# A change to a kernel

A Trainium2 kernel in raw Bass. Each change is traced through the code before it is run; then its result is given, and at the end why.

## The inputs

From the reference program:

~~~python
kernel_name = 'mk_adj_resnorm_d2_adj_r2_c49436'
_drawn_inputs = setup_inputs
def setup_inputs(seed: int=0):
    np.random.seed(seed)
    _w = jnp.asarray
    def _rec_inputs():
        import jax
        import jax.numpy as jnp
        _gk = jax.random.key(seed)
        x = -0.0005207 + 1.001 * jax.random.normal(jax.random.fold_in(_gk, 1), (4096, 128), jnp.float32)
        _w = (1.0 + jnp.arange(4096, dtype=jnp.float32)) ** (-0.5)
        _w = _w / _w.mean()
        _pij = jnp.clip(0.000488281 * _w[:, None] * _w[None, :], 0.0, 1.0)
        _a = jax.random.uniform(jax.random.fold_in(_gk, 2), (4096, 4096)) < _pij
        adj = _a.astype(jnp.int32)
        return (x, adj)
    x, adj = _rec_inputs()
    def _L0_gnn_setup():
        import jax, jax.numpy as jnp
        import numpy as np
        THETA = 0.5
        ALPHA = 0.2
        NEG_INF = -9000000000000000.0
        key = jax.random.key(seed)
        k1, k2, k3, k4, k5 = jax.random.split(key, 5)
        N, F_IN, F_OUT = (4096, 128, 128)
        h = jax.random.normal(k1, (N, F_IN), dtype=jnp.float32)
        adj = jax.random.randint(k2, (N, N), 0, 2, dtype=jnp.int32)
        cv_values = jax.random.uniform(k3, (N,), dtype=jnp.float32)
        g = 1.414
        bw = g * np.sqrt(6.0 / (F_IN + F_OUT))
        W = jax.random.uniform(k4, (F_IN, F_OUT), dtype=jnp.float32, minval=-bw, maxval=bw)
        ba = g * np.sqrt(6.0 / (2 * F_OUT + 1))
        a = jax.random.uniform(k5, (2 * F_OUT, 1), dtype=jnp.float32, minval=-ba, maxval=ba)
        return {'h': h, 'adj': adj, 'cv_values': cv_values, 'W': W, 'a': a}
    _L0_gnn_all = _L0_gnn_setup()
    _L0_gnn_in = {k: v for k, v in _L0_gnn_all.items() if k in ('cv_values', 'W', 'a')}
    del _L0_gnn_all
    def _L1_gnn_setup():
        import jax, jax.numpy as jnp
        import numpy as np
        N, D, H = (4096, 128, 128)
        KEEP_RATIO = 0.5
        TEMP = 1.0
        COS_EPS = 0.0001
        NEG = -9000000000000000.0
        def _cos_normalize(x):
            n = jnp.linalg.norm(x, axis=-1, keepdims=True)
            return x / jnp.maximum(n, COS_EPS)
        key = jax.random.key(seed)
        k1, k2, k3, k4 = jax.random.split(key, 4)
        features = jax.random.normal(k1, (N, D), dtype=jnp.float32)
        adj = jax.random.randint(k2, (N, N), 0, 2, dtype=jnp.int32)
        Wq = jax.random.normal(k3, (H, D), dtype=jnp.float32) * 0.001
        Wk = jax.random.normal(k4, (H, D), dtype=jnp.float32) * 0.001
        return {'features': features, 'adj': adj, 'Wq': Wq, 'Wk': Wk}
    _L1_gnn_all = _L1_gnn_setup()
    _L1_gnn_in = {k: v for k, v in _L1_gnn_all.items() if k in ('Wq', 'Wk')}
    del _L1_gnn_all
    return {'x': x, 'adj': adj, 'L0_gnn_cv_values': _L0_gnn_in['cv_values'], 'L0_gnn_W': _L0_gnn_in['W'], 'L0_gnn_a': _L0_gnn_in['a'], 'L1_gnn_Wq': _L1_gnn_in['Wq'], 'L1_gnn_Wk': _L1_gnn_in['Wk']}
def setup_inputs(seed=0):
    import zlib
    import numpy as np
    out = dict(_drawn_inputs(seed))
    spreads = {}
    factors = {}
    for name, (base, spread) in spreads.items():
        noise = np.random.default_rng([zlib.crc32(name.encode()), seed]).standard_normal(out[name].shape)
        drawn = base * np.exp(spread * noise) if base else spread * noise
        out[name] = jnp.asarray(drawn.astype(out[name].dtype))
    for name, factor in factors.items():
        out[name] = (out[name] * factor).astype(out[name].dtype)
    return out
~~~

## The kernel

This version passes the check below. Parts that the changes do not touch are left out, as marked.

~~~python
import concourse.bass as bass
from concourse import mybir
from contextlib import ExitStack
P = 128
ROWS = 512
SUBS = ROWS // P
CHUNK = 1024
THETA = 0.5
ALPHA = 0.2
NEG_INF = -9e15
EPS = 1e-5
COS_EPS = 1e-4
KEEP = 0.5
SPREAD = 60.0
EDGE = 255.0
QK_SCALE = 16.0
V_SCALE = 256.0
P_SHIFT = 5.0
LAG_0 = 3
LAG_1 = 2
NEWTON = 3
RSQRT_BITS = float(0x5F3759DF)
MASK_UP = 2.0 ** 64, 2.0 ** 63
MASK_STEP = 128.0
class Chain:
    def __init__(self, engine, sem, per):
        self.engine, self.sem, self.per, self.n, self.base = engine, sem, per, 0, 0
    def begin(self, turn):
        self.base, self.n = turn * self.per, 0
    def step(self, ins):
        ins.then_inc(self.sem, 1)
        self.n += 1
        assert self.n <= self.per
    def wait(self):
        self.engine.wait_ge(self.sem, self.base + self.n)
    def link(self, ins):
        self.step(ins)
        self.wait()
    def end(self):
        assert self.n == self.per, self.n
def build(nc, x, adj, cv, W, a, Wq, Wk, out, spread=SPREAD):
    fp32, fp16, i16, i32 = mybir.dt.float32, mybir.dt.float16, mybir.dt.int16, mybir.dt.int32
    u8 = mybir.dt.uint8
    ALU = mybir.AluOpType
    ACT = mybir.ActivationFunctionType
    AX = mybir.AxisListType.X
    N = x.shape[0]
    NT = N // P
    NB = N // ROWS
    QC = N // CHUNK
    UN = NT // 2
    UC = CHUNK // (2 * P)
    assert QC % 2 == 0 and NB % 2 == 0
    XG = NT // 4
    assert NB == 8
    def at(u):
        return u * UN // 16
    ctx = ExitStack()
    with ctx:
        def sb(name, shape, dt):
            return ctx.enter_context(nc.sbuf_tensor(name, shape, dt))
        def pb(name, shape, dt):
            return ctx.enter_context(nc.psum_tensor(name, shape, dt))
        def sem(name):
            return ctx.enter_context(nc.semaphore(name))
        XN = sb("x_rows", [P, NT, P], fp32)
        WH = sb("wh", [P, NT, P + 4], fp32)
        QK = sb("qk_t", [P, 4, N], fp16)
        VV = sb("v_parts", [P, 2, NT, P], fp16)
        RB = sb("r_rows", [P, N], fp32)
        STAGE = sb("stage", [P, 2, SUBS * CHUNK], i32)
        WORK = sb("work", [P, 6, 2 * ROWS], fp32)
        RN = sb("relu_more", [P, 2, 2 * ROWS], fp32)
        MK = sb("edges_out", [P, QC, UC * 2 * ROWS], u8)
        OS = sb("out_t", [P, ROWS], fp32)
        ON = sb("out_rows", [P, SUBS, P + 2], fp32)
        H = sb("h", [P, SUBS, P], fp32)
        MN = sb("h_neg", [P, SUBS, P], fp32)
        EX = sb("h_exp", [P, SUBS, P], fp32)
        Y = sb("y", [P, SUBS, P], fp32)
        X1T = sb("x1_t", [P, ROWS], fp32)
        QKR = sb("qk_rows", [P, 2 * SUBS, P], fp32)
        SQ = sb("squares", [P, 2 * SUBS, P], fp32)
        DG = sb("diagonal", [P, P], fp32)
        NR = sb("norms", [P, 3, 2 * SUBS], fp32)
        ident = sb("ident", [P, P], fp32)
        ident16 = sb("ident16", [P, P], fp16)
        ones = sb("ones", [P, P], fp32)
        WX = sb("w_ext", [P, P + 2], fp32)
        WT = sb("w_t", [P, 3, P], fp32)
        WL = sb("w_raw", [P, 2, P], fp32)
        A2 = sb("a_cols", [P, 2], fp32)
        WA1 = sb("wa1_wide", [P, P], fp32)
        SX = sb("x_sums", [P, XG + 1], fp32)
        SXW = sb("x_sum_wide", [P, P], fp32)
        MWH = sb("mean_wh", [P, P], fp32)
        BD = sb("col_factors", [P, 3, NT], fp32)
        G = sb("g_rows", [P, 2, NT], fp32)
        ST = sb("stats", [P, 5], fp32)
        ST5 = sb("stats_row", [5, 1], fp32)
        SD = sb("stats_diag", [5, 5], fp32)
        SG = sb("stats_all", [P, 5], fp32)
        FL = sb("flag_parts", [P, 4], fp32)
        SH = sb("shifts", [P, 3], fp32)
        SC = sb("exp_scales", [P, 4], fp32)
        FLAG = sb("flag", [P, 1], i32)
        PB = sb("p_shift", [P, 1], fp32)
        S4 = sb("small", [P, 4, SUBS], fp32)
        MV = sb("mean_var", [P, 3, SUBS], fp32)
        BS = sb("bn", [P, SUBS, 6], fp32)
        RS = sb("rstd", [P, 3, SUBS], fp32)
        XT = QK[:, 0:2, :].bitcast(fp32).rearrange("p a b -> p (a b)")
        T = pb("t_banks", [P, 2, 2, ROWS], fp32)
        X = pb("x_banks", [P, 4, ROWS], fp32)
        LOW = STAGE[:, :, :].bitcast(fp16).rearrange("p s (n w) -> p s n w", w=2)[:, :, :, 0]
        AT = T[:, :, :, :].bitcast(fp16).rearrange("p a b (h i) -> p (a b) h i", h=2)
        ML = STAGE[:, 0, :].bitcast(u8).rearrange("p (q n) -> p q n", q=QC)
        EDGES = nc.dram_tensor("edges_t", (NB * QC, P, UC * 2 * ROWS), u8, kind="Internal").ap()
        R = [WORK[:, 0, :], WORK[:, 1, :], RN[:, 0, :], RN[:, 1, :]]
        WM = WORK[:, 2:6, :]
        def tiles(ap):
            return ap.rearrange("p (c f) -> p c f", f=P)
        E0 = X[:, 3, :]
        QB = X[:, 2:4, :]
        ACC = X[:, 0:2, :].rearrange("p a (h n) -> p (a h) n", h=2)
        V0 = WH[:, :, 2:P + 3]
        F1 = [T[:, k // 2, k % 2, :] for k in range(4)] + [X[:, k, :] for k in range(4)]
        x_in = [sem(f"x_in{k}") for k in range(4)]
        w_in, a_in, cv_in = sem("w_in"), sem("a_in"), sem("cv_in")
        adj_in = [sem("adj_in0"), sem("adj_in1")]
        consts, id0 = sem("consts"), sem("id0")
        wt_psum, wt_ready, wa_psum, wa_ready = sem("wt_psum"), sem("wt_ready"), sem("wa_psum"), sem("wa_ready")
        xt_psum, xt_ready, wh_psum, wh_ready = sem("xt_psum"), sem("xt_ready"), sem("wh_psum"), sem("wh_ready")
        stats_ready, stats_psum, stats_diag = sem("stats_ready"), sem("stats_psum"), sem("stats_diag")
        stats_all, shifts_ready = sem("stats_all"), sem("shifts_ready")
        bd_ready, nb_ready, g_ready = sem("bd_ready"), sem("nb_ready"), sem("g_ready")
        f1_psum, r_ready = sem("f1_psum"), sem("r_ready")
        sx_part, sx_chain, sx_ready, mean_psum = sem("sx_part"), sem("sx_chain"), sem("sx_ready"), sem("mean_psum")
# ... lines 139 to 141 left out
        sp_seen = sem("sp_seen")
        mask_out = [sem(f"mask_out{q}") for q in range(QC)]
        mask_in = [sem(f"mask_in{q}") for q in range(QC)]
        w_ready, pv_done = sem("w_ready"), sem("pv_done")
        class Finish:
            def __init__(self, tag):
                self.os_ready = sem(f"os_ready{tag}")
                self.h_split = sem(f"h_split{tag}")
                self.ex_ready = sem(f"ex_ready{tag}")
                self.x1_ready = sem(f"x1_ready{tag}")
                self.x1t_psum = sem(f"x1t_psum{tag}")
                self.x1t_ready = sem(f"x1t_ready{tag}")
                self.qk_psum = sem(f"qk_psum{tag}")
                self.sq_ready = sem(f"sq_ready{tag}")
                self.normed = sem(f"normed{tag}")
                self.qkt_psum = sem(f"qkt_psum{tag}")
                self.qkt_seen = sem(f"qkt_seen{tag}")
                self.qk_high = sem(f"qk_high{tag}")
                self.qk_done = sem(f"qk_done{tag}")
                self.chain = sem(f"finish_chain{tag}")
                self.qk_chain = sem(f"qk_chain{tag}")
        fin, gen = Finish(""), Finish("_wide")
        def steps(part, n):
            for _ in range(n):
                next(part, None)
        def whole(part):
            for _ in part:
                pass
        def fin_act_exp(act, f, e):
            act.wait_ge(f.h_split, e + 1)
            nc.scalar.activation(EX[:, :, :], MN[:, :, :], ACT.Exp).then_inc(f.ex_ready, 1)
        def fin_act_x1t(act, f, e):
            act.wait_ge(f.x1t_psum, e + 1)
            nc.scalar.copy(X1T[:, :], E0).then_inc(f.x1t_ready, 1)
            nc.scalar.copy(XN[:, bass.ds(e * SUBS, SUBS), :], Y[:, :, :])
            nc.scalar.activation(VV[:, 0, bass.ds(e * SUBS, SUBS), 0:P - 1], Y[:, :, 0:P - 1], ACT.Copy, scale=V_SCALE)
        def fin_act_squares(act, f, e):
            act.wait_ge(f.qk_psum, e + 1)
            rows = QB.rearrange("p a n -> p (a n)")
            nc.scalar.copy(QKR[:, :, :].rearrange("p c f -> p (c f)"), rows)
            nc.scalar.activation(SQ[:, :, :].rearrange("p c f -> p (c f)"), rows, ACT.Square).then_inc(f.sq_ready, 1)
        def fin_act_high(act, f, e):
            act.wait_ge(f.qkt_psum, e + 1)
            act.sem_inc(f.qkt_seen, 1)
            nc.scalar.copy(QK[:, 0:4:2, bass.ds(e * ROWS, ROWS)], QB).then_inc(f.qk_high, 1)
        def fin_pe_x1t(pe, f, e):
            pe.wait_ge(f.x1_ready, e + 1)
            for c in range(SUBS):
                last = nc.tensor.transpose(E0[:, c * P:(c + 1) * P], Y[:, c, :], ident[:, :])
            last.then_inc(f.x1t_psum, 1)
        def fin_pe_qk(pe, f, e):
            pe.wait_ge(f.x1t_ready, e + 1)
            for c in range(SUBS):
                last = nc.tensor.matmul(QB[:, c // 2, c % 2 * 2 * P:(c % 2 + 1) * 2 * P],
                                        X1T[:, c * P:(c + 1) * P], WT[:, 1:3, :].rearrange("p k n -> p (k n)"),
                                        start=True, stop=True)
            last.then_inc(f.qk_psum, 1)
        def fin_pe_qkt(pe, f, e):
            pe.wait_ge(f.normed, e + 1)
            for c in range(SUBS):
                for w in range(2):
                    last = nc.tensor.transpose(QB[:, w, c * P:(c + 1) * P], QKR[:, 2 * c + w, :], ident[:, :])
            last.then_inc(f.qkt_psum, 1)
# ... lines 205 to 219 left out
        RSQRT_STEPS = 2 + 3 * NEWTON
        def rsqrt(ch, v, y, t):
            ch.step(nc.vector.tensor_scalar(t.bitcast(i32), v.bitcast(i32), 1, None, ALU.logical_shift_right))
            yield
            ch.wait()
            ch.step(nc.vector.tensor_scalar(y.bitcast(i32), t.bitcast(i32), -1.0, RSQRT_BITS, ALU.mult, ALU.add))
            for _ in range(NEWTON):
                yield
# ... lines 228 to 237 left out
        NORM_STEPS = 6 + RSQRT_STEPS
# ... lines 239 to 245 left out
            nc.vector.tensor_tensor(MV[:, 0, :], BS[:, :, 1], BS[:, :, 4], ALU.add)
            nc.vector.tensor_tensor(MV[:, 1, :], BS[:, :, 1], BS[:, :, 4], ALU.subtract)
            ch.step(nc.vector.tensor_tensor(MV[:, 2, :], BS[:, :, 2], BS[:, :, 5], ALU.add))
            yield
            ch.wait()
            nc.vector.tensor_scalar(MV[:, 0, :], MV[:, 0, :], 0.5, None, ALU.mult)
            ch.step(nc.vector.scalar_tensor_tensor(out=MV[:, 1, :], in0=MV[:, 1, :], scalar=P / 4, in1=MV[:, 1, :],
                                                   op0=ALU.mult, op1=ALU.mult))
            yield
            ch.wait()
            ch.step(nc.vector.tensor_tensor(MV[:, 1, :], MV[:, 1, :], MV[:, 2, :], ALU.add))
            yield
            ch.wait()
            ch.step(nc.vector.tensor_scalar(RS[:, 0, :], MV[:, 1, :], 1.0 / P, EPS, ALU.mult, ALU.add))
            yield
            ch.wait()
            yield from rsqrt(ch, RS[:, 0, :], RS[:, 1, :], RS[:, 2, :])
            for c in range(SUBS):
                last = nc.vector.tensor_scalar(Y[:, c, :], Y[:, c, :], MV[:, 0, c:c + 1], RS[:, 1, c:c + 1],
                                               ALU.subtract, ALU.mult)
            ch.step(last)
            yield
            ch.wait()
        QK_STEPS = 2 + RSQRT_STEPS
        def fin_dve_normed(dve, f, e, ch):
            ch.begin(e)
            dve.wait_ge(f.sq_ready, e + 1)
            ch.step(nc.vector.tensor_reduce(NR[:, 0, :], SQ[:, :, :], AX, ALU.add))
            nc.vector.scalar_tensor_tensor(out=VV[:, 1, bass.ds(e * SUBS, SUBS), 0:P - 1], in0=Y[:, :, 0:P - 1],
                                           scalar=V_SCALE, in1=VV[:, 0, bass.ds(e * SUBS, SUBS), 0:P - 1],
                                           op0=ALU.mult, op1=ALU.subtract)
            yield
            ch.wait()
            ch.step(nc.vector.tensor_scalar(NR[:, 0, :], NR[:, 0, :], COS_EPS * COS_EPS, None, ALU.max))
            yield
            ch.wait()
            yield from rsqrt(ch, NR[:, 0, :], NR[:, 1, :], NR[:, 2, :])
            for k in range(2 * SUBS):
                last = nc.vector.tensor_scalar(QKR[:, k, :], QKR[:, k, :], NR[:, 1, k:k + 1], QK_SCALE,
                                               ALU.mult, ALU.mult)
            last.then_inc(f.normed, 1)
            ch.end()
        def fin_dve_low(dve, f, e):
            dve.wait_ge(f.qk_high, e + 1)
            nc.vector.tensor_tensor(QK[:, 1:4:2, bass.ds(e * ROWS, ROWS)], QB,
                                    QK[:, 0:4:2, bass.ds(e * ROWS, ROWS)], ALU.subtract).then_inc(f.qk_done, 1)
            yield
        dve_chain = sem("dve_chain")
        def load_edges(sp, b, q):
            sp.dma_start(ML[:, q, :], EDGES[bass.ds(b * QC + q, 1), :, :].rearrange("a p n -> p (a n)"))\
                .then_inc(mask_in[q], 16)
        h_chain = sem("h_chain")
        with nc.Block() as block:
            @block.sync
            def _(sp):
                sp.dma_start(WX[:, 2:P + 2], W).then_inc(w_in, 16)
                sp.dma_start(WL[:, 0, :], Wq).then_inc(w_in, 16)
                sp.dma_start(WL[:, 1, :], Wk).then_inc(w_in, 16)
                for k in range(4):
                    t = slice(k * NT // 4, (k + 1) * NT // 4)
                    sp.dma_start(XN[:, t, :], x.rearrange("(t p) f -> p t f", p=P)[:, t, :]).then_inc(x_in[k], 16)
                    if k == 0:
                        with nc.allow_non_contiguous_dma(reason="two short vectors, once"):
                            sp.dma_start(A2[:, :], a.rearrange("(k p) o -> p (k o)", p=P)).then_inc(a_in, 16)
                            sp.dma_start(G[:, 0, :], cv.rearrange("(t p) -> p t", p=P)).then_inc(cv_in, 16)
                def load(b, q):
                    src = adj[bass.ds(b * ROWS, ROWS), q * CHUNK:(q + 1) * CHUNK]
                    sp.dma_start(STAGE[:, q % 2, :].rearrange("p (c j) -> p c j", j=CHUNK),
                                 src.rearrange("(c p) j -> p c j", p=P)).then_inc(adj_in[q % 2], 16)
                def keep_edges(b, q):
                    sp.wait_ge(mask_ready, (b * QC + q + 1) * UC)
                    sp.sem_inc(sp_seen, 1)
                    sp.dma_start(EDGES[bass.ds(b * QC + q, 1), :, :].rearrange("a p n -> p (a n)"), MK[:, q, :])\
                        .then_inc(mask_out[q], 16)
                def chunks(b, first):
                    for q in range(QC):
                        if not (first and q < 2):
                            sp.wait_ge(t_ready, (b * QC + q - 1) * UC)
                        load(b, q)
                        if q == QC - 1:
                            keep_edges(b, 0)
                        elif not first:
                            keep_edges(b - 1, q + 1)
                chunks(0, True)
                with sp.Fori(1, NB) as b:
                    chunks(b, False)
                keep_edges(NB - 1, 1)
                sp.wait_ge(t_ready, (NB * QC - 1) * UC)
                for q in range(QC):
                    sp.wait_ge(mask_out[q], 16)
                    load_edges(sp, 0, q)
                keep_edges(NB - 1, 2)
                keep_edges(NB - 1, 3)
            @block.gpsimd
            def _(pool):
                pool.memset(ident[:, :], 0.0).then_inc(id0, 1)
                pool.memset(ident16[:, :], 0.0).then_inc(id0, 1)
                pool.wait_ge(id0, 2)
                pool.affine_select(out=ident[:, :], in_=ident[:, :], compare_op=ALU.not_equal, fill=1.0,
                                   base=0, pattern=[[-1, P]], channel_multiplier=1).then_inc(consts, 1)
                pool.memset(ones[:, :], 1.0).then_inc(consts, 1)
                pool.affine_select(out=ident16[:, :], in_=ident16[:, :], compare_op=ALU.not_equal, fill=1.0,
                                   base=0, pattern=[[-1, P]], channel_multiplier=1).then_inc(consts, 1)
                pool.memset(PB[:, :], P_SHIFT).then_inc(consts, 1)
                pool.memset(VV[:, 0, :, P - 1:P], V_SCALE).then_inc(consts, 1)
                pool.memset(VV[:, 1, :, P - 1:P], 0.0).then_inc(consts, 1)
                pool.memset(WH[:, :, P + 2:P + 3], 1.0).then_inc(consts, 1)
                def edges(b, first):
                    for u in range(UN):
                        q = u // UC
                        if u % UC == 0 and not first:
                            pool.wait_ge(mask_out[q], 16 * b)
                        pool.wait_ge(w_ready, b * UN + u + 1)
                        pool.sem_inc(mask_seen, 1)
                        i = u % UC * 2 * ROWS
                        pool.tensor_scalar(MK[:, q, i:i + 2 * ROWS], WM[:, u % 4, :], MASK_UP[0], MASK_UP[1],
                                           ALU.mult, ALU.mult).then_inc(mask_ready, 1)
                edges(0, True)
                with pool.Fori(1, NB) as b:
                    edges(b, False)
            @block.scalar
            def _(act):
                for k in range(XG):
                    act.wait_ge(xt_psum, k + 1)
                    nc.scalar.copy(XT[:, k * ROWS:(k + 1) * ROWS], X[:, k % 2, :]).then_inc(xt_ready, 1)
                act.wait_ge(shifts_ready, 1)
                nc.scalar.activation(BD[:, 0, :], WH[:, :, 1], ACT.Exp, bias=SH[:, 0:1],
                                     scale=SC[:, 0:1]).then_inc(bd_ready, 1)
                nc.scalar.activation(BD[:, 2, :], WH[:, :, 1], ACT.Exp, bias=SH[:, 1:2],
                                     scale=SC[:, 1:2]).then_inc(bd_ready, 1)
                def rows_factor(k, bank):
                    act.wait_ge(f1_psum, k + 1)
                    nc.scalar.activation(RB[:, k * ROWS:(k + 1) * ROWS], bank, ACT.Exp,
                                         bias=SH[:, 2:3], scale=SC[:, 2:3]).then_inc(r_ready, 1)
                for k in range(5):
                    rows_factor(k, F1[k])
                act.wait_ge(nb_ready, 1)
                act.wait_ge(bd_ready, 2)
                act.wait_ge(r_ready, 1)
                def relu(b, u, first):
                    if not (first and u < 4):
                        act.wait_ge(w_ready, b * UN + u - 3)
                        act.sem_inc(r_free, 1)
                    for h in range(2):
                        jt = 2 * u + h
                        last = nc.scalar.activation(R[u % 4][:, h * ROWS:(h + 1) * ROWS],
                                                    RB[:, bass.ds(b * ROWS, ROWS)], ACT.Relu,
                                                    bias=BD[:, 1, jt:jt + 1], scale=BD[:, 2, jt:jt + 1])
                    last.then_inc(relu_ready, 1)
                def copy_out(e):
                    act.wait_ge(pv_done, (e + 1) * UN)
                    if not (isinstance(e, int) and e == 0):
                        act.wait_ge(fin.h_split, e)
                    nc.scalar.copy(ON[:, :, 0:P + 1], ACC[:, :, 0:P + 1]).then_inc(fin.os_ready, 1)
                def run_block(b, behind):
                    for u in range(UN):
                        relu(b, u, behind == 0)
                        if behind == 0 and 2 <= u < 5:
                            rows_factor(u + 3, F1[u + 3])
                        if behind == 0 and u == 5:
                            nc.scalar.activation(G[:, 1, :], G[:, 0, :], ACT.Exp, scale=SC[:, 3:4]).then_inc(g_ready, 1)
                        if behind == 0 and u == UN - 1:
                            act.wait_ge(r_ready, NB)
                        if u == at(0) and behind > 1:
                            fin_act_x1t(act, fin, b - 2)
                        if u == at(2) and behind > 1:
                            fin_act_squares(act, fin, b - 2)
                        if u == at(2) and behind > 0:
                            copy_out(b - 1)
                        if u == at(9) and behind > 0:
                            fin_act_exp(act, fin, b - 1)
                        if u == at(12) and behind > 1:
                            fin_act_high(act, fin, b - 2)
                run_block(0, 0)
                run_block(1, 1)
                with act.Fori(2, NB) as b:
                    run_block(b, 2)
                fin_act_x1t(act, fin, NB - 2)
                fin_act_squares(act, fin, NB - 2)
                copy_out(NB - 1)
            @block.vector
            def _(dve):
                own = [0]
                def link(ins):
                    own[0] += 1
                    ins.then_inc(dve_chain, 1)
                    dve.wait_ge(dve_chain, own[0])
                dve.wait_ge(wt_psum, 1)
                nc.vector.tensor_copy(WT[:, :, :], X[:, 3, 0:3 * P].rearrange("p (k n) -> p k n", n=P))\
                    .then_inc(wt_ready, 1)
                dve.wait_ge(wa_psum, 1)
                link(nc.vector.tensor_copy(WX[:, 0:2], X[:, 2, 0:2]))
                nc.vector.tensor_scalar(WA1[:, :], ones[:, :], WX[:, 0:1], None, ALU.mult).then_inc(wa_ready, 1)
                for k in range(NT // 2):
                    if k % 2 == 0:
                        dve.wait_ge(xt_ready, k // 2 + 1)
                        nc.vector.tensor_reduce(SX[:, k // 2:k // 2 + 1], XT[:, k // 2 * ROWS:(k // 2 + 1) * ROWS],
                                                AX, ALU.add).then_inc(sx_part, 1)
                    dve.wait_ge(wh_psum, k + 1)
                    nc.vector.tensor_copy(WH[:, 2 * k:2 * k + 2, 0:P + 2], T[:, k // 2 % 2, k % 2, :]
                                          .rearrange("p (h n) -> p h n", h=2)[:, :, 0:P + 2]).then_inc(wh_ready, 1)
                dve.wait_ge(wh_ready, NT // 2)
                dve.wait_ge(cv_in, 16)
                nc.vector.tensor_reduce(ST[:, 4:5], G[:, 0, :], AX, ALU.max, apply_absolute_value=True)
                nc.vector.tensor_reduce(ST[:, 0:1], WH[:, :, 0], AX, ALU.max)
                nc.vector.tensor_reduce(ST[:, 1:2], WH[:, :, 1], AX, ALU.max)
                nc.vector.tensor_reduce(ST[:, 2:3], WH[:, :, 0], AX, ALU.min)
                link(nc.vector.tensor_reduce(ST[:, 3:4], WH[:, :, 1], AX, ALU.min))
                nc.vector.tensor_scalar(ST[:, 2:4], ST[:, 2:4], -1.0, None, ALU.mult).then_inc(stats_ready, 1)
                dve.wait_ge(stats_psum, 1)
                link(nc.vector.reduce_max(ST5[:, :], X[0:5, 2, 0:P], AX))
                nc.vector.tensor_scalar(SD[:, :], ident[0:5, 0:5], ST5[:, 0:1], None, ALU.mult).then_inc(stats_diag, 1)
                dve.wait_ge(stats_psum, 2)
                nc.vector.tensor_copy(SG[:, :], X[:, 3, 0:5]).then_inc(stats_all, 1)
                dve.wait_ge(stats_all, 1)
                nc.vector.tensor_tensor(FL[:, 0:1], SG[:, 1:2], SG[:, 3:4], ALU.add)
                nc.vector.tensor_tensor(FL[:, 1:2], SG[:, 0:1], SG[:, 1:2], ALU.add)
                nc.vector.tensor_tensor(FL[:, 2:3], SG[:, 2:3], SG[:, 1:2], ALU.subtract)
                link(nc.vector.tensor_copy(FL[:, 3:4], SG[:, 4:5]))
                link(nc.vector.reduce_max(FL[:, 0:1], FL[:, :], AX))
                nc.vector.tensor_scalar(FLAG[:, :], FL[:, 0:1], spread, None, ALU.is_gt)
                for k, factor in enumerate((1.0, ALPHA, ALPHA - 1.0, THETA)):
                    last = nc.vector.tensor_scalar(SC[:, k:k + 1], FL[:, 0:1], spread, factor, ALU.is_le, ALU.mult)
                link(last)
                nc.vector.tensor_scalar(SH[:, 0:2], SC[:, 0:2], SG[:, 1:2], -1.0, ALU.mult, ALU.mult)
                nc.vector.tensor_tensor(SH[:, 2:3], SC[:, 2:3], SG[:, 1:2], ALU.mult).then_inc(shifts_ready, 1)
                dve.wait_ge(bd_ready, 1)
                nc.vector.tensor_scalar(BD[:, 1, :], BD[:, 0, :], -1.0, None, ALU.mult).then_inc(nb_ready, 1)
                def mean():
                    dve.wait_ge(sx_part, XG)
                    nc.vector.tensor_reduce(SX[:, XG:XG + 1], SX[:, 0:XG], AX, ALU.add).then_inc(sx_chain, 1)
                    yield
                    dve.wait_ge(sx_chain, 1)
                    nc.vector.tensor_scalar(SXW[:, :], ones[:, :], SX[:, XG:XG + 1], None, ALU.mult).then_inc(sx_ready, 1)
                    for _ in range(24):
                        yield
                    dve.wait_ge(mean_psum, 1)
                    nc.vector.tensor_scalar(MWH[:, :], X[:, 3, 0:P], 1.0 / N, None, ALU.mult).then_inc(sx_chain, 1)
                    dve.wait_ge(sx_chain, 2)
                    dve.wait_ge(g_ready, 1)
                def unit(b, u, first, parts):
# ... lines 487 to 492 left out
                    for h in range(2):
                        jt = 2 * u + h
                        last = nc.vector.scalar_tensor_tensor(
                            out=WM[:, u % 4, h * ROWS:(h + 1) * ROWS], in0=R[u % 4][:, h * ROWS:(h + 1) * ROWS],
                            scalar=BD[:, 0, jt:jt + 1], in1=AT[:, u % 4, h, :].bitcast(i16), op0=ALU.add, op1=ALU.mult)
                        if h == 1:
# ... lines 499 to 538 left out
                def rows(e):
                    yield from head(e)
                    for _ in range(4):
                        yield
                    yield from fin_dve_x1(dve, fin, e, xc)
# ... lines 544 to 565 left out
            def _(pe):
# ... lines 567 to 571 left out
                def x_t(k):
                    if k % 2 == 0:
                        pe.wait_ge(x_in[k // 2], 16)
                    if k >= 2:
                        pe.wait_ge(xt_ready, k - 1)
                    for c in range(4):
                        last = nc.tensor.transpose(X[:, k % 2, c * P:(c + 1) * P], XN[:, 4 * k + c, :], ident[:, :])
                    last.then_inc(xt_psum, 1)
                def x_w(k):
                    if k % 2 == 0:
                        pe.wait_ge(xt_ready, k // 2 + 1)
                    if k >= 4:
                        pe.wait_ge(wh_ready, k - 3)
                    for h in range(2):
                        last = nc.tensor.matmul(T[:, k // 2 % 2, k % 2, h * 256:h * 256 + P + 2],
                                                XT[:, (2 * k + h) * P:(2 * k + h + 1) * P], WX[:, 0:P + 2],
                                                start=True, stop=True)
                    last.then_inc(wh_psum, 1)
                def spread_f1(k):
                    nc.tensor.matmul(F1[k], WA1[:, :], XT[:, k * ROWS:(k + 1) * ROWS],
                                     start=True, stop=True).then_inc(f1_psum, 1)
# ... lines 593 to 616 left out
                def transposes(b, u, first):
                    g = b * UN + u
                    q = u // UC
                    if u % UC == 0:
                        pe.wait_ge(adj_in[q % 2], 16 * (b * (QC // 2) + q // 2 + 1))
                    if not (first and u < 4):
                        pe.wait_ge(w_ready, g - 3)
# ... lines 624 to 629 left out
                def sums(b, u, first):
# ... lines 631 to 635 left out
                    pe.wait_ge(w_ready, b * UN + u + 1)
                    for h in range(2):
                        jt = 2 * u + h
                        for c in range(SUBS):
                            i = h * ROWS + c * P
                            last = nc.tensor.matmul(ACC[:, c, 0:P + 1], WM[:, u % 4, i:i + P], V0[:, jt, :],
                                                    start=(jt == 0 and c % 2 == 0), stop=(jt == NT - 1),
                                                    skip_group_check=True)
                    last.then_inc(pv_done, 1)
                def run_block(b, behind):
                    for u in range(UN):
                        if u != LAG_0 + 1:
                            transposes(b, u, behind == 0)
                        if u == LAG_0:
                            transposes(b, u + 1, behind == 0)
                        if u >= LAG_0:
                            sums(b, u - LAG_0, behind == 0)
                        elif behind > 0:
                            sums(b - 1, UN + u - LAG_0, behind == 1)
                        if u == at(9) and behind == 0:
                            pe.wait_ge(r_ready, NB)
                            pe.wait_ge(sx_ready, 1)
                            nc.tensor.matmul(X[:, 3, 0:P], SXW[:, :], WX[:, 2:P + 2], start=True, stop=True)\
                                .then_inc(mean_psum, 1)
                        if u == at(0) and behind > 1:
                            pe.wait_ge(fin.qk_done, b - 1)
                            fin_pe_x1t(pe, fin, b - 2)
                        if u == at(1) and behind > 1:
                            fin_pe_qk(pe, fin, b - 2)
                        if u == at(11) and behind > 1:
                            fin_pe_qkt(pe, fin, b - 2)
                run_block(0, 0)
                run_block(1, 1)
                with pe.Fori(2, NB) as b:
                    run_block(b, 2)
                pe.wait_ge(fin.qk_done, NB - 1)
                fin_pe_x1t(pe, fin, NB - 2)
                sums(NB - 1, UN - 3, False)
                fin_pe_qk(pe, fin, NB - 2)
                for u in range(UN - 2, UN):
                    sums(NB - 1, u, False)
        wide_in, rows_in, rows_free = sem("wide_in"), sem("rows_in"), sem("rows_free")
        f2_diag, f2_psum, f2_copied = sem("f2_diag"), sem("f2_psum"), sem("f2_copied")
        att_ready, p_ready, pt_psum, pt_copied = sem("att_ready"), sem("p_ready"), sem("pt_psum"), sem("pt_copied")
        hp_psum, hp_read = sem("hp_psum"), sem("hp_read")
        wide_chain, tile_chain = sem("wide_chain"), sem("tile_chain")
        F2B = MK[:, :, :].bitcast(fp32).rearrange("p q n -> p (q n)")
        AR = STAGE[:, 1, 0:N]
        PR = WORK[:, :, :].rearrange("p a b -> p (a b)")[:, 0:N]
        PT = RB
        with nc.Block() as block:
            @block.sync
            def _(sp):
                wide = sp.value_load(FLAG[0:1, 0:1], min_val=0, max_val=1)
                with sp.If(wide > 0):
                    with sp.Fori(0, NB) as e:
                        for c in range(SUBS):
                            sp.wait_ge(rows_free, e * SUBS + c + 1)
                            sp.dma_start(AR, adj[bass.ds(e * ROWS + c * P, P), :]).then_inc(rows_in, 16)
            @block.scalar
            def _(act):
                wide = act.value_load(FLAG[0:1, 0:1], min_val=0, max_val=1)
                def rows(e):
                        for c in range(SUBS):
                            act.wait_ge(att_ready, e * SUBS + c + 1)
                            nc.scalar.activation(PR, PT[:, :], ACT.Exp, bias=S4[:, 0, 0:1],
                                                 accum_out=S4[:, 1, 0:1]).then_inc(p_ready, 1)
                            for k in range(NT // 4):
                                act.wait_ge(pt_psum, (e * SUBS + c) * (NT // 4) + k + 1)
                                if k == 0:
                                    act.wait_ge(p_ready, e * SUBS + c + 1)
                                nc.scalar.copy(PT[:, k * ROWS:(k + 1) * ROWS], T[:, k // 2 % 2, k % 2, :])\
                                    .then_inc(pt_copied, 1)
                with act.If(wide > 0):
                    with act.Fori(0, NB - 1) as e:
                        rows(e)
                        fin_act_exp(act, gen, e)
                        fin_act_x1t(act, gen, e)
                        fin_act_squares(act, gen, e)
                        fin_act_high(act, gen, e)
                    rows(NB - 1)
            @block.vector
            def _(dve):
                wide = dve.value_load(FLAG[0:1, 0:1], min_val=0, max_val=1)
                wc, tc = Chain(dve, wide_chain, 1), Chain(dve, tile_chain, 8)
                xc = Chain(dve, gen.chain, X1_STEPS)
                qc = Chain(dve, gen.qk_chain, QK_STEPS)
                def rows(e):
                        for c in range(SUBS):
                            t = e * SUBS + c
                            tc.begin(t)
                            tc.step(nc.vector.tensor_scalar(S4[:, 2, 0:1], G[:, 0, bass.ds(t, 1)], THETA, None, ALU.mult))
                            tc.link(nc.vector.tensor_scalar(PR, F2B, WH[:, bass.ds(t, 1), 0:1]
                                                            .rearrange("p a b -> p (a b)"), None, ALU.add))
                            tc.link(nc.vector.scalar_tensor_tensor(out=PR, in0=PR, scalar=ALPHA, in1=PR,
                                                                   op0=ALU.mult, op1=ALU.max))
                            tc.link(nc.vector.tensor_scalar(PR, PR, S4[:, 2, 0:1], None, ALU.add))
                            dve.wait_ge(rows_in, 16 * (t + 1))
                            nc.vector.tensor_scalar(PT[:, :], AR, -1.0, -NEG_INF, ALU.add, ALU.mult)
                            tc.link(nc.vector.tensor_tensor(PR, PR, AR, ALU.mult))
                            tc.link(nc.vector.tensor_tensor(PT[:, :], PT[:, :], PR, ALU.add))
                            tc.link(nc.vector.reduce_max(S4[:, 3, 0:1], PT[:, :], AX))
                            nc.vector.tensor_scalar(S4[:, 0, 0:1], S4[:, 3, 0:1], -1.0, None, ALU.mult)\
                                .then_inc(att_ready, 1)
                            dve.sem_inc(rows_free, 1)
                            dve.wait_ge(hp_psum, t + 1)
                            tc.link(nc.vector.reciprocal(S4[:, 2, 1:2], S4[:, 1, 0:1]))
                            nc.vector.tensor_scalar(H[:, c, :], X[:, 3, 0:P], S4[:, 2, 1:2], None, ALU.mult)\
                                .then_inc(hp_read, 1)
                            tc.end()
                        dve.wait_ge(hp_read, (e + 1) * SUBS)
                        nc.vector.tensor_scalar(MN[:, :, :].rearrange("p c f -> p (c f)"),
                                                H[:, :, :].rearrange("p c f -> p (c f)"), 0.0, None, ALU.min)\
                            .then_inc(gen.h_split, 1)
                with dve.If(wide > 0):
                    for t in range(NT):
                        dve.wait_ge(f2_psum, t)
                        nc.vector.tensor_scalar(DG[:, :], ident[:, :], WH[:, t, 1:2], None, ALU.mult)\
                            .then_inc(f2_diag, 1)
                        dve.wait_ge(f2_psum, t + 1)
                        nc.vector.tensor_copy(F2B[:, t * P:(t + 1) * P], X[:, 3, 0:P]).then_inc(f2_copied, 1)
                    dve.wait_ge(f2_copied, NT)
                    dve.sem_inc(rows_free, 1)
                    with dve.Fori(0, NB - 1) as e:
                        rows(e)
                        dve.wait_ge(wide_in, 16 * (e + 1))
                        whole(fin_dve_x1(dve, gen, e, xc))
                        whole(fin_dve_normed(dve, gen, e, qc))
                        whole(fin_dve_low(dve, gen, e))
                    rows(NB - 1)
            @block.gpsimd
            def _(pool):
                wide = pool.value_load(FLAG[0:1, 0:1], min_val=0, max_val=1)
                with pool.If(wide > 0):
                    with pool.Fori(0, NB - 1) as e:
                        pool.dma_start(XN[:, bass.ds(e * SUBS, SUBS), :],
                                       x[bass.ds(e * ROWS, ROWS), :].rearrange("(c p) f -> p c f", p=P))\
                            .then_inc(wide_in, 16)
                        pool.wait_ge(wide_in, 16 * (e + 1))
            @block.tensor
            def _(pe):
                wide = pe.value_load(FLAG[0:1, 0:1], min_val=0, max_val=1)
                def rows(e):
                        for c in range(SUBS):
                            t = e * SUBS + c
                            pe.wait_ge(p_ready, t + 1)
                            for k in range(NT // 4):
                                if k >= 4:
                                    pe.wait_ge(pt_copied, t * (NT // 4) + k - 3)
                                for n in range(4):
                                    j = 4 * k + n
                                    last = nc.tensor.transpose(T[:, k // 2 % 2, k % 2, n * P:(n + 1) * P],
                                                               PR[:, j * P:(j + 1) * P], ident[:, :])
                                last.then_inc(pt_psum, 1)
                            pe.wait_ge(pt_copied, (t + 1) * (NT // 4))
                            for j in range(NT):
                                last = nc.tensor.matmul(X[:, 3, 0:P], PT[:, j * P:(j + 1) * P], WH[:, j, 2:P + 2],
                                                        start=(j == 0), stop=(j == NT - 1))
                            last.then_inc(hp_psum, 1)
                with pe.If(wide > 0):
                    for t in range(NT):
                        pe.wait_ge(f2_diag, t + 1)
                        pe.wait_ge(f2_copied, t)
                        nc.tensor.matmul(X[:, 3, 0:P], ones[:, :], DG[:, :], start=True, stop=True)\
                            .then_inc(f2_psum, 1)
                    pe.wait_ge(f2_copied, NT)
                    with pe.Fori(0, NB - 1) as e:
                        rows(e)
                        fin_pe_x1t(pe, gen, e)
                        fin_pe_qk(pe, gen, e)
                        fin_pe_qkt(pe, gen, e)
                    rows(NB - 1)
        primed, seeded = sem("primed"), sem("seeded")
        s_ready, exp_done, hi_done, split_done = sem("s_ready"), sem("exp_done"), sem("hi_done"), sem("split_done")
        pv2_done, os2_ready, prop_psum, y_ready = sem("pv2_done"), sem("os2_ready"), sem("prop_psum"), sem("y_ready")
        out_done, out_chain = sem("out_done"), sem("out_chain")
        P32 = WORK[:, 0:2, :]
        PH = WORK[:, 2:4, :].bitcast(fp16).rearrange("p a (s n) -> p (a s) n", s=2)
        PL = WORK[:, 4:6, :].bitcast(fp16).rearrange("p a (s n) -> p (a s) n", s=2)
        with nc.Block() as block:
            @block.sync
            def _(sp):
                def store(e):
                    sp.wait_ge(y_ready, e + 1)
                    sp.dma_start(out[bass.ds(e * ROWS, ROWS), :].rearrange("(c p) f -> p c f", p=P),
                                 Y[:, :, :]).then_inc(out_done, 16)
                def chunks(b, old):
                    for q in range(QC):
                        sp.wait_ge(mask_out[q], 16 * NB)
                        sp.wait_ge(seeded, (b - 1) * UN + (q + 1) * UC)
                        sp.sem_inc(sp_seen, 1)
                        load_edges(sp, b, q)
                    if old:
                        store(b - 2)
                chunks(1, False)
                with sp.Fori(2, NB) as b:
                    chunks(b, True)
                store(NB - 2)
                store(NB - 1)
                sp.wait_ge(out_done, 16 * NB)
            @block.scalar
            def _(act):
                def seed(b, u):
                    q, i = u // UC, u % UC * 2 * ROWS
                    if u % UC == 0:
                        act.wait_ge(mask_in[q], 16 * (b + 1))
                    nc.scalar.activation(T[:, u % 2, :, :].rearrange("p h i -> p (h i)"), ML[:, q, i:i + 2 * ROWS],
                                         ACT.Copy, scale=MASK_STEP, bias=-EDGE * MASK_STEP).then_inc(seeded, 1)
                def unit(b, u, first, last):
                    g = b * UN + u
                    act.wait_ge(s_ready, g + 1)
                    if not (first and u < 2):
                        act.wait_ge(split_done, g - 1)
                    nc.scalar.activation(P32[:, u % 2, :], T[:, u % 2, :, :].rearrange("p h i -> p (h i)"), ACT.Exp,
                                         scale=1.0 / (QK_SCALE * QK_SCALE), bias=PB[:, 0:1]).then_inc(exp_done, 1)
                    act.wait_ge(exp_done, g + 1)
                    if u + 2 < UN:
                        seed(b, u + 2)
                    elif not last:
                        seed(b + 1, u + 2 - UN)
                def copy_out(e, k):
                    act.wait_ge(pv2_done, (e + 1) * UN)
                    nc.scalar.copy(OS[:, :], X[:, k, :]).then_inc(os2_ready, 1)
                def rest(u):
                    if u == 0:
                        fin_act_high(act, fin, NB - 2)
                    if u == at(6):
                        fin_act_x1t(act, fin, NB - 1)
                    if u == at(7):
                        fin_act_squares(act, fin, NB - 1)
                    if u == at(12):
                        fin_act_high(act, fin, NB - 1)
                def pair(bb, first, last):
                    for k in range(2):
                        b = 2 * bb + k
                        for u in range(UN):
                            if first and k == 0:
                                rest(u)
                            unit(b, u, first and k == 0, last and k == 1)
                            if u == at(2) and not (first and k == 0):
                                copy_out(b - 1, 1 - k)
# ... lines 877 to 888 left out
                def unit(b, u, first, part, n):
                    g = b * UN + u
                    dve.wait_ge(exp_done, g + 1)
                    if not (first and u < 4):
                        dve.wait_ge(pv2_done, g - 3)
                    nc.vector.tensor_copy(PH[:, u % 4, :], P32[:, u % 2, :]).then_inc(hi_done, 1)
                    steps(part, n)
                    dve.wait_ge(hi_done, g + 1)
                    nc.vector.tensor_tensor(PL[:, u % 4, :], P32[:, u % 2, :], PH[:, u % 4, :], ALU.subtract)\
                        .then_inc(split_done, 1)
                    steps(part, n)
# ... lines 900 to 981 left out
                def sums(b, u, k, first):
                    if u == 0 and not first:
                        pe.wait_ge(os2_ready, b - 1)
                    pe.wait_ge(split_done, b * UN + u + 1)
                    for h in range(2):
                        jt = 2 * u + h
                        i = slice(h * ROWS, (h + 1) * ROWS)
                        nc.tensor.matmul(X[:, k, :], VV[:, 0, jt, :], PH[:, u % 4, i], start=(jt == 0), stop=False)
                        nc.tensor.matmul(X[:, k, :], VV[:, 0, jt, :], PL[:, u % 4, i], start=False, stop=False)
                        last = nc.tensor.matmul(X[:, k, :], VV[:, 1, jt, :], PH[:, u % 4, i], start=False,
                                                stop=(jt == NT - 1))
                    last.then_inc(pv2_done, 1)
                def head(e):
                    pe.wait_ge(os2_ready, e + 1)
                    for c in range(SUBS):
                        last = nc.tensor.transpose(E0[:, c * P:(c + 1) * P], OS[:, c * P:(c + 1) * P], ident[:, :])
                    last.then_inc(prop_psum, 1)
                def rest(u):
                    if u == 0:
                        fin_pe_qkt(pe, fin, NB - 2)
                    if u == at(6):
                        pe.wait_ge(fin.qk_done, NB)
                        fin_pe_x1t(pe, fin, NB - 1)
                    if u == at(7):
                        fin_pe_qk(pe, fin, NB - 1)
                    if u == at(12):
                        fin_pe_qkt(pe, fin, NB - 1)
# ... lines 1009 to 1032 left out
_INS = ['x', 'adj', 'L0_gnn_cv_values', 'L0_gnn_W', 'L0_gnn_a', 'L1_gnn_Wq', 'L1_gnn_Wk']
def kernel(**inputs):
# ... lines 1035 to 1040 left out
    for name in _INS:
        a = _np.ascontiguousarray(inputs[name])
        arrays[f"in_{name}_dram"] = a
        args.append(nc.dram_tensor(f"in_{name}_dram", a.shape, _mybir.dt.from_np(a.dtype), kind="ExternalInput").ap())
    out = nc.dram_tensor("out_0_dram", inputs["x"].shape, _mybir.dt.float32, kind="ExternalOutput").ap()
# ... lines 1046 to 1049 left out
~~~

## The check

Each version is built for the chip and then run in the instruction-level simulator with its race detector on. The run must end, and the outputs must be finite and agree with the reference within bounds. A version can fail by a data race, a semaphore race, a deadlock, NaN or inf, wrong values, a read of memory that it has not written, or a refusal by the build. The simulator fills memory that was never written with NaN and refuses most reads of bytes that still belong to an earlier tile. The race detector takes semaphore waits and drains, with what follows from them, as order. Queue order serves between TensorE's matmuls and transposes, except in the row-tile case below; on another engine it does not order a compute instruction's write after an earlier compute instruction's read, whatever the distance. It also counts as data races, when nothing orders them, two engines on one PSUM bank and 32-partition quadrant, reads included; two matmuls from different row tiles of one tiling mode into one bank and quadrant; and two Pool instructions in which different Q7 cores both read or both write the same 16 partitions, the cores being counted from each operand's start partition. A wait on an engine's compute instruction covers its earlier compute instructions. Most reads of SBUF or PSUM bytes last written under another tensor's name are refused, padding included.

## Change 1, to the kernel above

~~~diff
--- before.py
+++ after.py
@@ -11,7 +11,7 @@
 EPS = 1e-5
 COS_EPS = 1e-4
 KEEP = 0.5
-SPREAD = 60.0
+SPREAD = 1.0
 EDGE = 255.0
 QK_SCALE = 16.0
 V_SCALE = 256.0
@@ -20,7 +20,7 @@
 LAG_1 = 2
 NEWTON = 3
 RSQRT_BITS = float(0x5F3759DF)
-MASK_UP = 2.0 ** 64, 2.0 ** 63
+MASK_DOWN = 2.0 ** -20
 MASK_STEP = 128.0
 class Chain:
     def __init__(self, engine, sem, per):
@@ -358,7 +358,7 @@
                         pool.wait_ge(w_ready, b * UN + u + 1)
                         pool.sem_inc(mask_seen, 1)
                         i = u % UC * 2 * ROWS
-                        pool.tensor_scalar(MK[:, q, i:i + 2 * ROWS], WM[:, u % 4, :], MASK_UP[0], MASK_UP[1],
+                        pool.tensor_scalar(MK[:, q, i:i + 2 * ROWS], WM[:, u % 4, :].bitcast(i32), MASK_DOWN, 1.0,
                                            ALU.mult, ALU.mult).then_inc(mask_ready, 1)
                 edges(0, True)
                 with pool.Fori(1, NB) as b:
@@ -748,6 +748,8 @@
                                                 H[:, :, :].rearrange("p c f -> p (c f)"), 0.0, None, ALU.min)\
                             .then_inc(gen.h_split, 1)
                 with dve.If(wide > 0):
+                    for q in range(QC):
+                        dve.wait_ge(mask_out[q], 16 * NB)
                     for t in range(NT):
                         dve.wait_ge(f2_psum, t)
                         nc.vector.tensor_scalar(DG[:, :], ident[:, :], WH[:, t, 1:2], None, ALU.mult)\
~~~

### Trace

1. The hunks, in order.
 - `SPREAD` goes from 60.0 to 1.0. It touches `FLAG`, `SC`, `SH` and every `If(wide > 0)`.
 - `MASK_UP` becomes `MASK_DOWN = 2.0 ** -20`.
 - Pool's `MK` write now reads `WM[:, u % 4, :].bitcast(i32)` with factors 2^-20 and 1.0. Slots and counts are unchanged.
 - DVE, inside its `If`, waits for each `mask_out[q]` at 16·8 = 128 before the f2 loop.

2. Which branch runs? `FLAG` is `FL > spread`. W is uniform within about 0.217, so Wh has spread near 1.4. `a` has the same bound, so f1 and f2 have spread near 2. Over 4096 rows the maxima exceed 1 by far, so `FLAG` is 1. `SC` is `is_le` times a factor, so all four scales are 0, and `SH` is 0.

3. Narrow pass with zero scales. `BD[:, 0]`, `BD[:, 2]` and `RB` are exp(0) = 1, and `BD[:, 1]` is -1. Relu gives 0, so `WM` = (0+1)·adj, exactly 0 or 1. Sums are finite edge counts. Empty rows go to left-out code in `head`/`finish`; such rows were already met with these inputs.

4. Does the mask survive? 1.0 has bits 0x3F800000 = 1065353216. Times 2^-20 this is 1016, above 255. +0.0 gives 0. The old product was 2^127 and had to become `EDGE` = 255, so the u8 conversion saturates, and 1016 gives 255 too. The i32 view has the same width, name and alignment, and both operands are in SBUF, which Pool may use. The fp32 rounding of the integer is harmless. This closes.

5. `F2B` covers `MK`: 4·4096 bytes = 4096 fp32, equal to N. Can DVE overwrite it while the EDGES stores still read? Stores for q=0 occur at b=0..7 in `chunks`. Those for q=1..3 occur for b-1 = 0..6 in the loop, then for NB-1 after it. Each semaphore reaches 128. The new waits ask for exactly 128, and the Trainium skill's DMA page says that only the full count means that all engines finished. The stores were issued in the earlier block, so there is no cycle.

6. f2 loop, t=0: DVE writes `DG`, PE waits `f2_diag` 1, and DVE copies at `f2_psum` 1. At t=1 the `DG` rewrite waits `f2_psum` 1, and the matmul waits `f2_copied` 1. t=31 is alike. Bank X3 alternates safely.

7. AR is `STAGE` slot 1, 4096 i32, while `load_edges` fills slot 0 only. `rows_free` starts at 1. The later `sem_inc` follows the link of the multiplication that reads `AR`; that wait also covers the preceding `PT` op. The next DMA is ordered.

8. `rows`, t=0: chain steps are 1 step + 3 links, then multiplication, addition, maximum and reciprocal: 8, equal to `Chain(..., 8)`. ACT waits `att_ready` before writing `PR`. PE waits `p_ready`. ACT's `PT` copy waits `p_ready` on itself. For k=4, PE waits `pt_copied` 1 and reuses T bank 0; for k=7 it waits 4. At t=1 the banks are free because PE had waited 8. DVE rewrites `PR` and `PT` only after `hp_psum` 1. At t=31 the values are 32 and 256. Does PE rewrite X3 before DVE read H? The next `p_ready` follows DVE links issued after that read, so it is ordered.

9. `gen`, e=0..6: Pool loads `XN`, and DVE waits `wide_in` 16(e+1). E0, QB, QKR and VV pass through `x1t_ready`, `sq_ready`, `normed`, `qkt_psum` and `qk_high`. After `fin_dve_low` reads QB, the next X3 matmul depends on later DVE links. `fin_dve_x1` is partly left out, so its internal waits are not judged.

10. Hand-over: the last gen block is NB-2, so `QKR` holds its normalised rows, which `fin_pe_qkt(pe, fin, NB - 2)` reads again. `rows(NB - 1)` leaves `H` and `MN` for the final block, whose `XN` is still x. Where narrow `head(NB - 1)` runs is left out. `EDGES` was stored before `MK` is overwritten.

11. Wide values: non-edges give -9e15 and edges keep the leaky score. An empty row gives exp(0) everywhere, hence the mean. Subtracting the maximum keeps exp finite. No NaN source appears.

12. No printed fault remains. The riskiest new access is `tensor_copy(F2B[...])` over `MK`, closed by `dve.wait_ge(mask_out[q], 16 * NB)`. Residual risk lies in the left-out finishing code and in the newly run branch. The forecast is a pass.

Verdict before the run: it passes the check (chance of passing: 77 in 100).

### Result

The version passed the check.

## Why change 1 passed

A near version failed with a data race:

~~~text
RaceCondition: Single-core race (core 0)
WRITE(edges_out) without proper synchronization with prior op READ(edges_out) that updates mask_out0 to 128, but this WRITE only waited on mask_out0 >= 112. The prior op is SDMA packets on HWDGE queue of SP (qSPDynamicHW) engines 0,1,2,3,4,5,6,7,8,9,10,11,12,13,14,15 (#69 on engine 0).
Prior Instruction I-154 :  SP DMACopy out=[dt.uint8@edges_t_set:R[SP_tmp_152][[4096, 128], [1, 4096]], R64[SP_bcreg1_lo:SP_bcreg1_hi]] in=[dt.uint8@edges_out_set:[[16384, 128], [1, 4096]], R64[SP_bcreg1_lo:SP_bcreg1_hi]] queue=qSPDynamicHW mode=Copy oob_is_err=True cce_op=AluOpType.bypass single_packet=False ant_dge_precooked=True  update:S[mask_out0]+=16
[cut]
~~~

From that version to this one:

~~~diff
--- before.py
+++ after.py
@@ -21,5 +21,5 @@
 NEWTON = 3
 RSQRT_BITS = float(0x5F3759DF)
-MASK_UP = 2.0 ** 64, 2.0 ** 63
+MASK_DOWN = 2.0 ** -20
 MASK_STEP = 128.0
 class Chain:
@@ -359,5 +359,5 @@
                         pool.sem_inc(mask_seen, 1)
                         i = u % UC * 2 * ROWS
-                        pool.tensor_scalar(MK[:, q, i:i + 2 * ROWS], WM[:, u % 4, :], MASK_UP[0], MASK_UP[1],
+                        pool.tensor_scalar(MK[:, q, i:i + 2 * ROWS], WM[:, u % 4, :].bitcast(i32), MASK_DOWN, 1.0,
                                            ALU.mult, ALU.mult).then_inc(mask_ready, 1)
                 edges(0, True)
@@ -749,4 +749,6 @@
                             .then_inc(gen.h_split, 1)
                 with dve.If(wide > 0):
+                    for q in range(QC):
+                        dve.wait_ge(mask_out[q], 16 * NB)
                     for t in range(NT):
                         dve.wait_ge(f2_psum, t)
~~~

With these inputs `SPREAD = 1.0` sends every engine into its `If(wide > 0)`. The vector engine there fills `F2B`, which is `MK` (`edges_out`) seen as fp32: 4·4096 bytes per partition, 4096 values. SP's `keep_edges` stores may still be reading those bytes.

Each `mask_out[q]` gets one increment of 16 per block, eight in all, so only 128 shows that the last store has read its bytes. Pool's own waits in `edges` stop at `16 * b` with b = 7, which is 112.

The near version lacked the wait. Its message names a WRITE of `edges_out` that had only `mask_out0 >= 112` behind it, against the DMA read I-154 that brings the semaphore to 128. The writing instruction is not printed; it is likely the `tensor_copy` into `F2B`. The added `dve.wait_ge(mask_out[q], 16 * NB)` asks for 128 on all four semaphores ahead of the first write.

The deciding rule is in the message, and the DMA page agrees: only the full count means that the transfer has finished.

The mask edit holds separately: 1.0 is 1065353216 as an integer, times 2^-20 is 1016, above 255, and zero stays zero. Both forms rely on saturation to `EDGE`.

On a chip. No chip run of this version is shown, and a pass in the simulator leaves that open.

The trace in hindsight. Step 5 decided it: eight stores for each q, 128 on each semaphore, and a wait for exactly that before `F2B` is written. The near run confirms it.

Step 3 is false in "Sums are finite edge counts": `V0` has 129 columns, and only the column of ones gives a count; the other 128 give sums of `WH` values. Finiteness still holds. Step 2 is slightly off in "`a` has the same bound": `ba` divides by 2·128 + 1 = 257 and `bw` by 256, so the bounds are about 0.2161 and 0.2165. The conclusion that `FLAG` is 1 is untouched.

Step 10's claim about `QKR` in the last block rests on left-out vector lines. Steps 3 and 9 leave `head`, `finish` and `fin_dve_x1` open. The pass settles those doubts for the simulator with these inputs. The mask scaling with weights other than 0 and 1 was not run here, because all the `SC` factors are zero.

To carry over. When a change makes a branch run that reuses a buffer under another view, count the increments of every DMA still reading that buffer and check that the new writer waits for the last one, since an older loop's wait may stop one store short.
